# A change to a kernel

A Trainium2 kernel in raw Bass. Each change is traced through the code before it is run; then its result is given, and at the end why.

## The inputs

From the reference program:

~~~python
kernel_name = 'mk_decoder_preln_d2_seqx_r4_35be61'
~~~

The reference program's inputs, by name, type and shape:

~~~text
x: float32 [32, 128, 256]
ctx_1024: float32 [32, 128, 256]
mask_BxS2_bf1: bool [32, 128]
L0_attn_w_attn: float32 [768, 256]
L0_attn_b_attn: float32 [768]
L0_attn_w_proj: float32 [256, 256]
L0_attn_b_proj: float32 [256]
L0_attn_w_assign: float32 [64, 256]
L0_xattn_Wq: float32 [256, 256]
L0_xattn_bq: float32 [256]
L0_xattn_Wk: float32 [256, 256]
L0_xattn_bk: float32 [256]
L0_xattn_Wv: float32 [256, 256]
L0_xattn_bv: float32 [256]
L0_xattn_Wo: float32 [256, 256]
L0_xattn_bo: float32 [256]
L0_ffn_w_gate: float32 [1024, 256]
L0_ffn_w_up: float32 [1024, 256]
L0_ffn_w_down: float32 [256, 1024]
L1_attn_wq: float32 [256, 16, 16]
L1_attn_wk: float32 [256, 16, 16]
L1_attn_wv: float32 [256, 16, 16]
L1_attn_wo: float32 [256, 256]
L1_attn_omega: float32 [64, 16]
L1_attn_ln1_g: float32 [256]
L1_attn_ln1_b: float32 [256]
L1_attn_w1: float32 [256, 1024]
L1_attn_b1: float32 [1024]
L1_attn_w2: float32 [1024, 256]
L1_attn_b2: float32 [256]
L1_attn_ln2_g: float32 [256]
L1_attn_ln2_b: float32 [256]
L1_xattn_w_q: float32 [256, 256]
L1_xattn_w_k: float32 [256, 256]
L1_xattn_w_v: float32 [256, 256]
L1_xattn_w_o: float32 [256, 256]
L1_ffn_w1: float32 [8, 1024, 256]
L1_ffn_w2: float32 [8, 256, 512]
L1_ffn_router_w: float32 [8, 256]
~~~

## The kernel

This version passes the check below. Parts that the changes do not touch are left out, as marked.

~~~python
from contextlib import ExitStack
import numpy as np
import concourse.bass as bass
import concourse.mybir as mybir
F32 = mybir.dt.float32
BF16 = mybir.dt.bfloat16
U8 = mybir.dt.uint8
I32 = mybir.dt.int32
ALU = mybir.AluOpType
ACT = mybir.ActivationFunctionType
AX = mybir.AxisListType
P = 128
B, S, D = 32, 128, 256
CH = D // P
H, HD = 16, 16
HH = H // CH
VW = HD + 1
G = 4
GROUPS = B // G
UH = 4
UNITS = G * H // UH
NC = 32
GS = 64
KS = S + NC
KL = GS + NC
EPS = 1e-5
EPS_IN = 1e-6
ROUND = 1.5 * 2.0**23
MASK_FILL = -1e8
INNER = 1024
IC = INNER // P
# ... lines 32 to 37 stand in the diff
        self.sem = nc.alloc_semaphore(name)
        self.per_turn = per_turn
        if per_turn and start is None:
            nc.gpsimd.sem_inc(self.sem, per_turn)
    def at(self, r, k):
        return r * self.per_turn + k
class Ring:
    def __init__(self, ctx, nc, name, banks, jobs, skipped=None):
        self.banks = [ctx.enter_context(nc.psum_tensor(f"{name}_bank{b}", [P, 512], F32)) for b in range(banks)]
        self._filled = [nc.alloc_semaphore(f"{name}_filled{b}") for b in range(banks)]
        self._drained = [nc.alloc_semaphore(f"{name}_drained{b}") for b in range(banks)]
        self.place = {job: (i % banks, i // banks) for i, job in enumerate(jobs)}
        self.uses = [len(jobs[b::banks]) for b in range(banks)]
        skipped = len(jobs) if skipped is None else skipped
        for b in range(banks):
            for sem in (self._filled[b], self._drained[b]):
                nc.gpsimd.sem_inc(sem, len(range(b, skipped, banks)))
# ... lines 55 to 66 left out
def bc(ap, shape):
    return ap.to_broadcast(shape)
class Stream:
    def __init__(self, ctx, nc):
        def sb(n, s):
            return ctx.enter_context(nc.sbuf_tensor(n, s, F32))
        self.x = sb("stream", [P, B * D])
        self.mean = [sb(f"mean{i}", [P, B]) for i in range(2)]
        self.rstd = [sb(f"rstd{i}", [P, B]) for i in range(2)]
# ... lines 76 to 79 left out
def seq(r, t, width=D):
    return bass.ds(r * (G * width) + (t - G) * width, width)
def group(r, width):
    return bass.ds(r * (G * width) - G * width, G * width)
class Rows:
    def __init__(self, ctx, nc, name, dest, mean, rstd, eps):
        def sb(n, s):
            return ctx.enter_context(nc.sbuf_tensor(f"{name}_{n}", s, F32))
        self.dest, self.mean, self.rstd, self.eps = dest, mean, rstd, eps
        self.slot = sb("rows", [P, 2, D])
# ... lines 90 to 125 left out
class Region:
# ... lines 127 to 132 left out
    def take(self, *shape, dt=F32):
        per_word = 4 // np.dtype(mybir.dt.np(dt)).itemsize
        words = -(-int(np.prod(shape)) // per_word)
        assert self.taken + words <= self.raw.shape[1]
        flat = self.raw[:, self.taken:self.taken + words]
        self.taken += words
        if dt != F32:
            flat = flat.bitcast(dt)
        if len(shape) == 2:
            return flat.rearrange("p (a b) -> p a b", a=shape[0])
        return flat
class AttentionWeights:
    def __init__(self, nc, region, name, kind):
        self.name, self.kind = name, kind
# ... lines 147 to 160 left out
        self.loaded = Tally(nc, f"{name}_weights_loaded", 0)
        self.total = 16 * (4 + (4 if self.biased else 0) + (5 if self.own else 1) + (1 if kind == "masked" else 0))
# ... lines 163 to 185 left out
        self.loaded = Tally(nc, "bit_weights_loaded", 0)
# ... lines 187 to 191 left out
class PerformerWeights:
# ... lines 193 to 196 left out
        self.loaded = Tally(nc, "perf_weights_loaded", 0)
    def fetch(self, eng, io):
        for tile, key in ((self.wq, "wq"), (self.wk, "wk"), (self.wv, "wv"), (self.wo, "wo")):
            eng.dma_start(tile[:, :, :], io[f"perf_{key}"].rearrange("(c p) o -> p c o", p=P)).then_inc(self.loaded.sem, 16)
        eng.dma_start(self.omega[:, :], io["omega"]).then_inc(self.loaded.sem, 16)
        eng.dma_start(self.half_heads[:, :], io["half_heads"]).then_inc(self.loaded.sem, 16)
class MlpWeights:
    def __init__(self, nc, region):
        self.w1, self.w2, self.b1 = region.take(CH, INNER), region.take(IC, D), region.take(IC)
        self.g1, self.c1, self.g2, self.c2, self.b2 = (region.take(D) for _ in range(5))
        self.loaded = Tally(nc, "mlp_weights_loaded", 0)
    def fetch(self, eng, io):
        eng.dma_start(self.w1[:, :, :], io["mlp_w1"].rearrange("(c p) o -> p c o", p=P)).then_inc(self.loaded.sem, 16)
        eng.dma_start(self.w2[:, :, :], io["mlp_w2"].rearrange("(c p) o -> p c o", p=P)).then_inc(self.loaded.sem, 16)
        eng.dma_start(self.b1[:, :], io["mlp_b1"]).then_inc(self.loaded.sem, 16)
        for tile, key in ((self.g1, "ln1_g"), (self.c1, "ln1_b"), (self.g2, "ln2_g"), (self.c2, "ln2_b"), (self.b2, "b2")):
            eng.dma_start(tile[:, :], io[f"mlp_{key}"].partition_broadcast(P)).then_inc(self.loaded.sem, 16)
class RouterTables:
    def __init__(self, nc, region):
        self.router = region.take(CH, E)
# ... lines 217 to 228 stand in the diff
def load_phase(nc, st, io, ident, following):
    with ExitStack() as ctx:
        x_loaded = Tally(nc, "ld_x_loaded", 0)
        const_loaded = Tally(nc, "ld_const_loaded", 0)
        stats_ready = Tally(nc, "ld_stats_ready", 0)
        half_ready = Tally(nc, "ld_half_ready", 0)
        aggr_ready = Tally(nc, "ld_aggr_ready", 0)
        var_ready = Tally(nc, "ld_var_ready", 0)
        raw = ctx.enter_context(nc.sbuf_tensor("ld_raw", [P, B, 6], F32))
        mv = ctx.enter_context(nc.sbuf_tensor("ld_mv", [P, B, 2], F32))
        var = ctx.enter_context(nc.sbuf_tensor("ld_var", [P, B], F32))
        mhalf = ctx.enter_context(nc.sbuf_tensor("ld_mhalf", [P, B], F32))
        block = ctx.enter_context(nc.Block())
        @block.sync
        def _(sp):
            for q in range(4):
                n = B // 4
                sp.dma_start(st.x[:, q * n * D:(q + 1) * n * D].rearrange("p (n d) -> p n d", n=n),
                             io["x"].rearrange("(n p) d -> p n d", p=P)[:, q * n:(q + 1) * n, :]).then_inc(x_loaded.sem, 16)
            sp.dma_start(ident[:, :], io["ident"]).then_inc(const_loaded.sem, 16)
            sp.wait_ge(const_loaded.sem, 16)
        @block.scalar
        def _(act):
            following.fetch(act, io)
        @block.vector
        def _(dve):
            dve.wait_ge(x_loaded.sem, 64)
            for b in range(B):
                dve.bn_stats(raw[:, b, :], st.x[:, b * D:(b + 1) * D]).then_inc(stats_ready.sem, 1)
            dve.wait_ge(stats_ready.sem, B)
            for b in range(B):
                dve.bn_aggr(mv[:, b, :], raw[:, b, :]).then_inc(aggr_ready.sem, 1)
        @block.gpsimd
        def _(pool):
            pool.memset(mhalf[:, :], -0.5).then_inc(half_ready.sem, 1)
            pool.wait_ge(aggr_ready.sem, B)
            pool.tensor_copy(st.mean[0][:, :], mv[:, :, 0])
            pool.tensor_scalar(var[:, :], mv[:, :, 1], EPS, None, ALU.add).then_inc(var_ready.sem, 1)
            pool.wait_ge(var_ready.sem, 1)
            pool.wait_ge(half_ready.sem, 1)
            pool.tensor_tensor(st.rstd[0][:, :], var[:, :], mhalf[:, :], ALU.pow).then_inc(var_ready.sem, 1)
def attention_phase(nc, st, io, ident, name, kind, weights, following):
# ... lines 271 to 276 left out
    mean, rstd = st.mean[st.now], st.rstd[st.now]
# ... lines 278 to 286 left out
    with ExitStack() as ctx:
        def sb(n, s, dt=F32):
            return ctx.enter_context(nc.sbuf_tensor(f"{name}_{n}", s, dt))
        def tally(n, per, start=None):
            return Tally(nc, f"{name}_{n}", per, start)
        wq, wk, wv, wo, spread = weights.wq, weights.wk, weights.wv, weights.wo, weights.spread
        loaded, all_loaded = weights.loaded, weights.total
        if biased:
            bq, bk, bv, bo = weights.bq, weights.bk, weights.bv, weights.bo
        if own:
# ... lines 297 to 300 left out
            pair = sb("pair", [P, G * GS // 2])
# ... lines 302 to 311 left out
        xn = sb("xn", [P, G, D])
        xT = sb("xT", [P, CH, G, KC])
# ... lines 314 to 326 left out
        xn_ready = tally("xn_ready", G, 0)
# ... lines 328 to 338 left out
        rows = Rows(ctx, nc, name, st.x, mean_next, rstd_next, EPS)
# ... lines 340 to 343 left out
        block = ctx.enter_context(nc.Block())
        @block.sync
        def _(sp):
            if own:
                following.fetch(sp, io)
            else:
                context = io["ctx"].rearrange("(n p) d -> p n d", p=P)
                sp.dma_start(cin[:, :, :], context[:, 0:G, :]).then_inc(ctx_loaded.sem, 16)
                if kind == "masked":
                    sp.dma_start(mrow[:, :], io["mask"][1, :].partition_broadcast(P)).then_inc(ctx_loaded.sem, 16)
                following.fetch(sp, io)
                with sp.Fori(1, GROUPS, 1) as r:
                    sp.wait_ge(wide.filled(("cT", CH - 1)), wide.full(r - 1, ("cT", CH - 1)))
                    sp.dma_start(cin[:, :, :], context[:, bass.ds(r * G, G), :]).then_inc(ctx_loaded.sem, 16)
                    if kind == "masked":
                        sp.wait_ge(mask_ready.sem, mask_ready.at(r - 1, 1))
                        sp.dma_start(mrow[:, :].rearrange("p (a k) -> p a k", a=1),
                                     io["mask"][bass.ds(r + 1, 1), :].partition_broadcast(P)).then_inc(ctx_loaded.sem, 16)
# ... lines 362 to 404 left out
        def _(pe):
# ... lines 406 to 425 left out
            def prepare(r, part):
# ... lines 427 to 453 left out
                if own and part in (4, 5):
                    for t in range((part - 4) * 2, (part - 4) * 2 + 2):
                        pe.wait_ge(wide.drained(("v", t)), wide.free(r, ("v", t)))
                        for rows, at, n in ((0, 0, GS), (0, GS, GS), (GS, S, NC)):
                            col = D if at == GS else 0
# ... lines 459 to 470 left out
            def attend(r, more):
# ... lines 472 to 502 left out
                def values(u):
# ... lines 504 to 508 left out
                    for h in range(UH):
                        col = (g * UH + h) * VW
# ... lines 511 to 597 left out
        def _(dve):
# ... lines 599 to 606 left out
            def prepare_self(r, part):
                pairs = [P, G * GS // 2, 2]
                logits = wide.bank("logits")[:, 0:G * GS].rearrange("p (n k) -> p n k", k=2)
                e2, w2 = (a[:, :, :].rearrange("p t (n k) -> p (t n) k", k=2) for a in (expo, wts))
# ... lines 611 to 627 left out
                    dve.tensor_reduce(pair[:, :], e2, AX.X, ALU.add).then_inc(wide.drained("logits"), 1)
# ... lines 629 to 714 left out
def bitlinear_phase(nc, st, io, weights, following):
    mean, rstd = st.mean[st.now], st.rstd[st.now]
# ... lines 717 to 719 left out
    with ExitStack() as ctx:
        def sb(n, s, dt=F32):
            return ctx.enter_context(nc.sbuf_tensor(f"bit_{n}", s, dt))
        def tally(n, per, start=None):
# ... lines 724 to 726 left out
        rawf, identb, loaded = weights.raw, weights.identb, weights.loaded
# ... lines 728 to 730 left out
        xn = sb("xn", [P, G, D])
# ... lines 732 to 755 left out
        rows = Rows(ctx, nc, "bit", st.x, st.mean[st.now ^ 1], st.rstd[st.now ^ 1], EPS)
# ... lines 757 to 760 left out
        block = ctx.enter_context(nc.Block())
        @block.sync
        def _(sp):
            following.fetch(sp, io)
        @block.gpsimd
        def _(pool):
            rows.pool_start(pool)
            pool.memset(ones[:, :], 1.0).then_inc(ones_ready.sem, 1)
            pool.wait_ge(wstep.sem, 1)
            with pool.Fori(1, GROUPS + 1, 1) as r:
                for s in range(1, STEPS):
                    if s - 1 < G - 1:
                        t = s - 1
                        pool.wait_ge(hr_ready.sem, hr_ready.at(r, t + 1))
                        before = (r, ("hT", t - 2)) if t >= 2 else (r - 1, ("hT", t + 2))
                        pool.wait_ge(turned.filled(before[1]), turned.full(*before))
                        pool.tensor_tensor(hq[:, t % 2, :], h[:, t % 2, :], bc(round_col[:, :], [P, INNER]),
                                           ALU.subtract).then_inc(hq_ready.sem, 1)
                    if 0 <= s - 4 < G:
                        rows.store(pool, r, s - 4)
                rows.store_stats(pool, r)
        @block.tensor
        def _(pe):
# ... lines 784 to 788 left out
            def prepare(r):
# ... lines 790 to 792 left out
                for t in range(G):
                    for c in range(CH):
                        col = c * G * S + t * S
# ... lines 796 to 908 left out
                dve.tensor_scalar(xqT[:, :, :].rearrange("p c k -> p (c k)"), turned.bank("xT")[:, :].bitcast(BF16),
                                  127.0, -128.0, ALU.min, ALU.max).then_inc(turned.drained("xT"), 1)
# ... lines 911 to 974 left out
def performer_phase(nc, st, io, ident, y, weights, following):
    mean, rstd = st.mean[st.now], st.rstd[st.now]
# ... lines 977 to 983 left out
    with ExitStack() as ctx:
        def sb(n, s, dt=F32):
            return ctx.enter_context(nc.sbuf_tensor(f"perf_{n}", s, dt))
        def tally(n, per, start=None):
            return Tally(nc, f"perf_{n}", per, start)
        wq, wk, wv, wo, loaded = weights.wq, weights.wk, weights.wv, weights.wo, weights.loaded
        omega, half_heads = weights.omega, weights.half_heads
        floor = sb("floor", [P, 1])
        xn = sb("xn", [P, G, D])
        kept = sb("kept", [P, G, D])
        xT = sb("xT", [P, CH, G * S])
# ... lines 995 to 1006 left out
        xn_ready = tally("xn_ready", G, 0)
# ... lines 1008 to 1015 left out
        rows = Rows(ctx, nc, "perf", y, st.mean_in, st.rstd_in, EPS_IN)
# ... lines 1017 to 1020 left out
        block = ctx.enter_context(nc.Block())
        @block.sync
        def _(sp):
            following.fetch(sp, io)
        @block.gpsimd
        def _(pool):
            rows.pool_start(pool)
            pool.memset(v[:, :, :, HD:VW], 1.0).then_inc(const_ready.sem, 1)
            pool.memset(kv[:, :, :, :], 0.0).then_inc(const_ready.sem, 1)
            pool.memset(floor[:, :], 1e-6 * NF ** 0.5).then_inc(const_ready.sem, 1)
            pool.wait_ge(const_ready.sem, 3)
            with pool.Fori(1, GROUPS + 1, 1) as r:
                for s in range(STEPS):
                    if s < UNITS:
                        pool.wait_ge(ex_ready.sem, ex_ready.at(r, s + 1))
                        flat = f[:, s % FS, :, :].rearrange("p h m -> p (h m)")
                        pool.tensor_tensor(flat, flat, bc(floor[:, :], [P, HH * NF]), ALU.add).then_inc(f_ready.sem, 1)
                    if s >= 12 and (s - 12) % 4 == 0 and (s - 12) // 4 < G:
                        t = (s - 12) // 4
                        rows.store(pool, r, t)
                rows.store_stats(pool, r)
        @block.tensor
        def _(pe):
# ... lines 1044 to 1051 left out
            def prepare(r, part):
# ... lines 1053 to 1075 left out
                if part == 4:
                    pe.wait_ge(square_ready.sem, square_ready.at(r, 2 * CH))
                    pe.wait_ge(wide.drained("squares"), wide.free(r, "squares"))
                    for t in range(G):
                        for w in range(2):
                            for c in range(CH):
                                col = (t * 2 + w) * H + c * HH
# ... lines 1083 to 1085 left out
            def attend(r, more):
# ... lines 1087 to 1094 left out
                def use(u):
# ... lines 1096 to 1103 left out
                    for j in range(4):
                        pair = c * 4 + j
# ... lines 1106 to 1113 left out
                def combine(u):
# ... lines 1115 to 1120 left out
                    for j in range(4):
                        pair = c * 4 + j
# ... lines 1123 to 1272 left out
def mlp_phase(nc, st, io, ident, y, weights, following):
    wide = [("hT", k) for k in range(IC)] + [("xT", c) for c in range(CH)]
    with ExitStack() as ctx:
        def sb(n, s, dt=F32):
            return ctx.enter_context(nc.sbuf_tensor(f"mlp_{n}", s, dt))
        def tally(n, per, start=None):
            return Tally(nc, f"mlp_{n}", per, start)
        w1, w2, b1, loaded = weights.w1, weights.w2, weights.b1, weights.loaded
# ... lines 1281 to 1297 left out
        rows = Rows(ctx, nc, "mlp", st.x, st.mean[st.now ^ 1], st.rstd[st.now ^ 1], EPS)
        hid = Ring(ctx, nc, "mlp_hid", 4, wide, skipped=IC)
        outs = Ring(ctx, nc, "mlp_outs", 4, list(range(G)))
        block = ctx.enter_context(nc.Block())
        @block.sync
        def _(sp):
            following.fetch(sp, io)
# ... lines 1305 to 1377 left out
        def _(dve):
# ... lines 1379 to 1392 left out
            def layer(r, more):
# ... lines 1394 to 1413 left out
                for t in range(G):
                    rows.wait_slot(dve, r, t)
                    dve.tensor_tensor(rows.slot[:, t % 2, :], st.x[:, seq(r, t)], z[:, t, :], ALU.add).then_inc(x_ready.sem, 1)
                    rows.take_stats(dve, r, t, x_ready.sem, x_ready.at(r, t + 1))
# ... lines 1418 to 1422 left out
class Tile:
    def __init__(self, r, c):
        self.number = r * 2 + c
        self.slot = c % 2
        self.use = r + c // 2
        self.exists = isinstance(r, int) is False or 0 <= c < TILES
HEAD = 5
def tile_steps(eng, step, tail):
    for c in range(HEAD):
        step(0, c)
    with eng.Fori(1, (TILES - HEAD) // 2 + 1, 1) as r:
        for j in range(2):
            step(r, HEAD - 2 + j)
    for c in range(TILES, TILES + tail):
# ... lines 1437 to 1463 stand in the diff
            def _(dve):
                def turn(r):
# ... lines 1466 to 1475 stand in the diff
            @block.gpsimd
            def _(pool):
                pool.wait_ge(zero_stored.sem, 16)
                def turn(r):
                    for k in range(2):
                        pool.wait_ge(zero_stored.sem, 16)
                        wait_count(pool, sent[k].sem, sent[k].at(r, -2 * G * 16))
                        pool.tensor_copy(index[:, k, :].rearrange("p (t w) -> p t w", w=2),
                                         place[:, bass.ds(r * (2 * G) + (k - 2) * G, G), :]).then_inc(index_ready[k].sem, 1)
                        pool.wait_ge(zero_stored.sem, 16)
                        pool.wait_ge(index_ready[k].sem, index_ready[k].at(r, 0))
                        pool.wait_ge(xn_ready[k].sem, xn_ready[k].at(r, 0))
                        for t in range(G):
# ... lines 1489 to 1552 stand in the diff
            return ctx.enter_context(nc.sbuf_tensor(f"route_{n}", s, dt))
        router, loaded = tables.router, tables.loaded
        xn, xT = sb("xn", [P, 2, G, D]), sb("xT", [P, 2, CH, G * S])
        zero_ready = Tally(nc, "route_zero_ready", 0)
        xn_ready = [Tally(nc, f"route_xn_ready{k}", G) for k in range(2)]
        turned = Ring(ctx, nc, "route_turned", 4, [(k, c) for k in range(2) for c in range(CH)])
        ring = Ring(ctx, nc, "route_logits", 2, list(range(2)))
# ... lines 1560 to 1567 stand in the diff
                sp.dma_start(w2[:, :].rearrange("p (e c o) -> p e c o", e=E, c=EC)[:, e],
# ... lines 1569 to 1578 stand in the diff
                        pe.wait_ge(turned.drained((k, c)), turned.free(r, (k, c)))
                        for t in range(G):
                            pe.wait_ge(xn_ready[k].sem, xn_ready[k].at(r, t + 1))
                            mm = pe.transpose(turned.bank((k, c))[:, t * P:(t + 1) * P], xn[:, k, t, c * P:(c + 1) * P], ident[:, :])
                        mm.then_inc(turned.filled((k, c)), 1)
                for k in range(2):
# ... lines 1585 to 1593 left out
        def _(act):
            with act.Fori(1, GROUPS // 2 + 1, 1) as r:
                for k in range(2):
                    for c in range(CH):
                        act.wait_ge(turned.filled((k, c)), turned.full(r, (k, c)))
                        act.wait_ge(ring.filled(k), ring.free(r, k))
                        act.copy(xT[:, k, c, :], turned.bank((k, c))[:, :]).then_inc(turned.drained((k, c)), 1)
        @block.vector
        def _(dve):
            with dve.Fori(1, GROUPS // 2 + 1, 1) as r:
                for k in range(2):
                    g = r * 2 + (k - 1)
                    for t in range(G):
                        dve.tensor_scalar(xn[:, k, t, :], st.x[:, seq(g, t)], mean[:, seq(g, t, 1)],
                                          rstd[:, seq(g, t, 1)], ALU.subtract, ALU.mult).then_inc(xn_ready[k].sem, 1)
                for k in range(2):
                    g = r * 2 + (k - 1)
                    dve.wait_ge(ring.filled(k), ring.full(r, k))
                    dve.tensor_scalar(logits[:, group(g, E)], ring.bank(k)[:, 0:G * E], 1.0, None, ALU.mult).then_inc(ring.drained(k), 1)
def sort_stage(nc, logits, tables, weight, place, owner):
    with ExitStack() as ctx:
        def sb(n, s, dt=F32):
            return ctx.enter_context(nc.sbuf_tensor(f"sort_{n}", s, dt))
        PAD = B // 2
        EPAD = E // 2
        earlier, tile_no, before, loaded = tables.earlier, tables.tile_no, tables.before, tables.loaded
        ones = sb("ones", [P, P], BF16)
        chosen = sb("chosen", [P, B * E], BF16)
        top, total, recip = sb("top", [P, B]), sb("total", [P, B]), sb("recip", [P, B])
# ... lines 1623 to 1626 left out
        run = [sb(f"run{i}", [P, PAD + B, E]) for i in range(2)]
        need = [sb(f"need{i}", [P, EPAD + E]) for i in range(2)]
        base = sb("base", [P, E])
        slot = sb("slot", [P, B, E])
# ... lines 1631 to 1636 left out
        chosen_ready, counted = Tally(nc, "sort_chosen_ready", 0), Tally(nc, "sort_counted", 0)
        step = Tally(nc, "sort_step", 0)
        before_bank = ctx.enter_context(nc.psum_tensor("sort_before_bank", [P, 512], F32))
        total_bank = ctx.enter_context(nc.psum_tensor("sort_total_bank", [P, 512], F32))
        block = ctx.enter_context(nc.Block())
        @block.gpsimd
        def _(pool):
            pool.memset(ones[:, :], 1.0).then_inc(cleared.sem, 1)
            for i in range(2):
                pool.memset(run[i][:, 0:PAD, :], 0.0).then_inc(cleared.sem, 1)
# ... lines 1647 to 1653 stand in the diff
            pe.matmul(total_bank[:, 0:B * E], ones[:, :], chosen[:, :], start=True, stop=True).then_inc(counted.sem, 1)
        @block.scalar
        def _(act):
            act.wait_ge(route_step.sem, 2)
            act.activation(prob[:, :, :], prob[:, :, :], ACT.Exp).then_inc(exp_ready.sem, 1)
        @block.vector
        def _(dve):
            each = logits[:, :].rearrange("p (b e) -> p b e", e=E)
            dve.tensor_reduce(top[:, :], each, AX.X, ALU.max).then_inc(route_step.sem, 1)
            dve.wait_ge(route_step.sem, 1)
            dve.tensor_tensor(prob[:, :, :], each, bc(top[:, :, None], [P, B, E]), ALU.subtract).then_inc(route_step.sem, 1)
            dve.wait_ge(exp_ready.sem, 1)
            dve.tensor_reduce(total[:, :], prob[:, :, :], AX.X, ALU.add).then_inc(route_step.sem, 1)
            dve.wait_ge(route_step.sem, 3)
# ... lines 1668 to 1674 stand in the diff
            dve.tensor_tensor(tied[:, :, :, :], other, this, ALU.is_equal).then_inc(route_step.sem, 1)
            flat_above, flat_tied = (a[:, :, :, :].rearrange("p t i j -> p t (i j)") for a in (above, tied))
            dve.wait_ge(route_step.sem, 7)
            dve.tensor_tensor(flat_tied, flat_tied, bc(before[:, :, :], [P, B, E * E]), ALU.mult).then_inc(route_step.sem, 1)
            dve.wait_ge(route_step.sem, 8)
# ... lines 1680 to 1688 left out
            for w in range(2):
                dve.scalar_tensor_tensor(kept_prob[w][:, :, :], rank[:, :, :], float(w), prob[:, :, :],
                                         ALU.is_equal, ALU.mult).then_inc(route_step.sem, 1)
# ... lines 1692 to 1712 left out
            for reach in (1, 2, 4):
                dve.wait_ge(step.sem, n)
                dve.tensor_tensor(need[1 - at][:, EPAD:], need[at][:, EPAD:], need[at][:, EPAD - reach:EPAD + E - reach],
                                  ALU.add).then_inc(step.sem, 1)
                at, n = 1 - at, n + 1
            dve.wait_ge(step.sem, n)
            dve.tensor_scalar(base[:, :], need[at][:, EPAD - 1:EPAD + E - 1], float(P), None, ALU.mult).then_inc(step.sem, 1)
            dve.tensor_tensor(slot[:, :, :], before_bank[:, 0:B * E].rearrange("p (b e) -> p b e", e=E),
                              run_end[:, PAD - 1:PAD + B - 1, :], ALU.add).then_inc(step.sem, 1)
            dve.tensor_tensor(reached[:, :, :], bc(tile_no[:, :, None], [P, TILES, E]),
                              bc(need[at][:, None, EPAD:], [P, TILES, E]), ALU.is_ge).then_inc(step.sem, 1)
            dve.wait_ge(step.sem, n + 3)
            dve.tensor_tensor(slot[:, :, :], slot[:, :, :], bc(base[:, None, :], [P, B, E]), ALU.add).then_inc(step.sem, 1)
            dve.tensor_reduce(count[:, :], reached[:, :, :], AX.X, ALU.add).then_inc(step.sem, 1)
            dve.wait_ge(step.sem, n + 5)
            for w in range(2):
                dve.tensor_tensor(mine[w][:, :, :].rearrange("p b e -> p (b e)"), slot[:, :, :].rearrange("p b e -> p (b e)"),
                                  flag[w][:, :], ALU.mult).then_inc(step.sem, 1)
            dve.tensor_scalar(owner[:, :], count[0:1, :], float(E - 1), None, ALU.min)
            dve.wait_ge(step.sem, n + 7)
            for w in range(2):
# ... lines 1734 to 1740 stand in the diff
        def bank(n):
# ... lines 1742 to 1756 stand in the diff
            def step(r, c):
# ... lines 1758 to 1771 stand in the diff
                t = Tile(r, c)
                if t.exists:
                    pe.wait_ge(x_loaded[t.slot], (t.use + 1) * 16)
                    wait_count(pe, x_kept, t.number)
                    for k in range(CH):
                        mm = pe.transpose(xT_bank[:, k * P:(k + 1) * P], xr[:, t.slot, k * P:(k + 1) * P], ident[:, :])
                    mm.then_inc(x_turned, 1)
                t = Tile(r, c - 1)
                if t.exists:
                    e = pe.value_load(owner[0:1, bass.ds(t.number, 1)], min_val=0, max_val=E - 1)
                    pe.wait_ge(x_kept, t.number + 1)
                    for banks, col, full, drained in ((gate_bank, 0, gate_full, silu_ready), (up_bank, EI, up_full, y_ready)):
                        wait_count(pe, drained, t.number - 1)
                        for k in range(CH):
                            mm = pe.matmul(banks[t.slot][:, :], xT[:, t.slot, k * P:(k + 1) * P],
                                           w1[:, bass.ds(e * W1 + (k * 2 * EI + col), EI)], start=(k == 0), stop=(k == CH - 1))
                        mm.then_inc(full, 1)
                t = Tile(r, c - 2)
                if t.exists:
                    pe.wait_ge(y_ready, t.number + 1)
                    wait_count(pe, y_kept, t.number)
                    for k in range(EC):
                        mm = pe.transpose(yT_bank[:, k * P:(k + 1) * P], y[:, t.slot, k * P:(k + 1) * P], ident[:, :])
                    mm.then_inc(y_turned, 1)
                t = Tile(r, c - 3)
# ... lines 1797 to 1803 stand in the diff
                    mm.then_inc(res_full, 1)
            pe.wait_ge(w_loaded.sem, 16 * 2 * E)
            tile_steps(pe, step, 3)
        @block.scalar
        def _(act):
            def step(r, c):
                t = Tile(r, c)
                if t.exists:
                    act.wait_ge(x_turned, t.number + 1)
                    wait_count(act, up_full, t.number - 1)
                    act.copy(xT[:, t.slot, :], xT_bank[:, 0:CH * P]).then_inc(x_kept, 1)
                t = Tile(r, c - 1)
                if t.exists:
                    act.wait_ge(gate_full, t.number + 1)
                    wait_count(act, y_ready, t.number - 1)
                    act.activation(sg[:, t.slot, :], gate_bank[t.slot][:, :], ACT.Silu).then_inc(silu_ready, 1)
                t = Tile(r, c - 2)
                if t.exists:
                    act.wait_ge(y_turned, t.number + 1)
                    wait_count(act, res_full, t.number - 1)
                    act.copy(yT[:, t.slot, :], yT_bank[:, :]).then_inc(y_kept, 1)
            tile_steps(act, step, 2)
        @block.vector
        def _(dve):
            def step(r, c):
                t = Tile(r, c - 1)
                if t.exists:
                    dve.wait_ge(up_full, t.number + 1)
# ... lines 1832 to 1842 stand in the diff
        ident = ctx.enter_context(nc.sbuf_tensor("ident", [P, P], F32))
        st = Stream(ctx, nc)
        even = Region(ctx, nc, "weights_even", 3 * CH * INNER + P // 2)
        odd = Region(ctx, nc, "weights_odd", 4 * CH * D + 3 * D)
        w_self = AttentionWeights(nc, even.restart(), "self", "self")
# ... lines 1848 to 1852 left out
        tables = RouterTables(nc, even.restart())
# ... lines 1854 to 1868 left out
        block = ctx.enter_context(nc.Block())
        @block.sync
        def _(sp):
            sp.dma_start(out.rearrange("(n p) d -> p n d", p=P), st.x[:, :].rearrange("p (n d) -> p n d", n=B)).then_inc(stored.sem, 16)
            sp.wait_ge(stored.sem, 16)
def tables():
# ... lines 1875 to 1882 left out
    rows = np.tile(rot, (HH, 1))
# ... lines 1884 to 1891 left out
    parts, rest = np.zeros((P, 1), np.float32), np.float64(-MASK_FILL)
    for i in range(3):
        parts[i] = np.float32(np.float64(rest).astype(bf16))
        rest -= np.float64(parts[i, 0])
    assert rest == 0
    return {
        "ident": np.eye(P, dtype=np.float32),
        "identb": np.eye(P, dtype=np.float32).astype(bf16),
# ... lines 1900 to 1905 stand in the diff
def chunked(vec):
    return vec.reshape(-1, P).T
def layout(a):
    swap = np.arange(D).reshape(-1, 2)[:, ::-1].reshape(-1)
    io = dict(tables())
    io["x"] = a["x"].reshape(B * S, D)
    io["ctx"] = a["ctx_1024"].reshape(B * S, D)
    mask = a["mask_BxS2_bf1"].reshape(GROUPS, G * S).view(np.uint8)
    io["mask"] = np.concatenate([mask[:1], mask])
# ... lines 1915 to 1939 left out
def kernel(**inputs):
# ... lines 1941 to 1944 left out
    io = {n: nc.dram_tensor(f"in_{n}", v.shape, mybir.dt.from_np(v.dtype), kind="ExternalInput").ap()
          for n, v in arrays.items()}
    out = nc.dram_tensor("out_0", (B * S, D), F32, kind="ExternalOutput").ap()
    program(nc, io, out)
    got = run_bass_kernel_spmd(nc, [{f"in_{n}": v for n, v in arrays.items()}], core_ids=[0])
    return got.results[0]["out_0"].reshape(B, S, D)
~~~

## The check

Each version is built for the chip and then run in the instruction-level simulator with its race detector on. The run must end, and the outputs must be finite and agree with the reference within bounds. A version can fail by a data race, a semaphore race, a deadlock, NaN or inf, wrong values, a read of memory that it has not written, or a refusal by the build. The simulator fills memory that was never written with NaN and refuses most reads of bytes that still belong to an earlier tile.

## Change 1, to the kernel above

~~~diff
--- before.py
+++ after.py
@@ -32,6 +32,7 @@
 NF = 64
 E, EI = 8, 512
 EC = EI // P
+ROW = D + 2
 TILES = (2 * B * S + E * (P - 1)) // P
 class Tally:
     def __init__(self, nc, name, per_turn, start=None):
@@ -217,12 +218,17 @@
         self.earlier = region.take(P, dt=BF16)
         self.tile_no = region.take(TILES)
         self.before = region.take(1, E * E)
+        self.home = region.take(2 * B)
+        self.spare = region.take(TILES)
         self.loaded = Tally(nc, "moe_tables_loaded", 0)
+        self.total = 16 * 6
     def fetch(self, eng, io):
         eng.dma_start(self.router[:, :, :], io["router"].rearrange("(c p) e -> p c e", p=P)).then_inc(self.loaded.sem, 16)
         eng.dma_start(self.earlier[:, :], io["earlier"]).then_inc(self.loaded.sem, 16)
         eng.dma_start(self.tile_no[:, :], io["tile_no"]).then_inc(self.loaded.sem, 16)
         eng.dma_start(self.before[:, 0, :], io["before"]).then_inc(self.loaded.sem, 16)
+        eng.dma_start(self.home[:, :], io["home"]).then_inc(self.loaded.sem, 16)
+        eng.dma_start(self.spare[:, :], io["spare"]).then_inc(self.loaded.sem, 16)
 def wait_count(eng, sem, count):
     if not isinstance(count, int) or count > 0:
         eng.wait_ge(sem, count)
@@ -1437,27 +1443,28 @@
         step(0, c)
 def experts_phase(nc, st, io, ident, out, tables):
     mean, rstd = st.mean[st.now], st.rstd[st.now]
-    slot_x = nc.dram_tensor("slot_x", (TILES * P, D), F32, kind="Internal").ap()
-    slot_y = nc.dram_tensor("slot_y", (TILES * P, D), F32, kind="Internal").ap()
+    slot_x = nc.dram_tensor("slot_x", (TILES * P, ROW), F32, kind="Internal").ap()
+    pair = nc.dram_tensor("pair", (2 * B * S + TILES * P, D), F32, kind="Internal").ap()
     W1, W2 = CH * 2 * EI, EC * D
     with ExitStack() as ctx:
         def keep(n, s, dt=F32):
             return ctx.enter_context(nc.sbuf_tensor(f"moe_{n}", s, dt))
         w1, w2 = keep("w1", [P, E * W1]), keep("w2", [P, E * W2])
         logits = keep("logits", [P, B * E])
-        zero = keep("zero", [P, 1, D])
+        unused = keep("unused", [P, 1, ROW])
         weight = [keep(f"weight{w}", [P, B]) for w in range(2)]
         place = keep("place", [P, B, 2], I32)
         owner = keep("owner", [1, TILES], I32)
         w_loaded = Tally(nc, "moe_weights_loaded", 0)
         zero_stored = Tally(nc, "moe_zero_stored", 0)
-        route_stage(nc, st, io, ident, logits, tables, zero, w1, w2, w_loaded, slot_x, zero_stored)
+        route_stage(nc, st, io, ident, logits, tables, unused, w1, w2, w_loaded, slot_x, zero_stored)
         sort_stage(nc, logits, tables, weight, place, owner)
         with ExitStack() as ctx2:
-            xn = ctx2.enter_context(nc.sbuf_tensor("scatter_xn", [P, 2, G, D], F32))
+            xn = ctx2.enter_context(nc.sbuf_tensor("scatter_xn", [P, 2, G, 2, ROW], F32))
             index = ctx2.enter_context(nc.sbuf_tensor("scatter_index", [P, 2, 2 * G], I32))
             xn_ready = [Tally(nc, f"scatter_xn_ready{k}", 1, 0) for k in range(2)]
             index_ready = [Tally(nc, f"scatter_index_ready{k}", 1, 0) for k in range(2)]
+            row_step = Tally(nc, "scatter_row_step", 4 * (G + 2))
             sent = [Tally(nc, f"scatter_sent{k}", 2 * G * 16, 0) for k in range(2)]
             block = ctx2.enter_context(nc.Block())
             @block.vector
@@ -1466,10 +1473,16 @@
                     for k in range(2):
                         g = r * 2 + (k - 1)
                         wait_count(dve, sent[k].sem, sent[k].at(r, -2 * G * 16))
-                        for t in range(G):
-                            norm = dve.tensor_scalar(xn[:, k, t, :], st.x[:, seq(g, t)], mean[:, seq(g, t, 1)],
-                                                     rstd[:, seq(g, t, 1)], ALU.subtract, ALU.mult)
-                        norm.then_inc(xn_ready[k].sem, 1)
+                        for w in range(2):
+                            for t in range(G):
+                                dve.tensor_scalar(xn[:, k, t, w, 0:D], st.x[:, seq(g, t)], mean[:, seq(g, t, 1)],
+                                                  rstd[:, seq(g, t, 1)], ALU.subtract, ALU.mult).then_inc(row_step.sem, 1)
+                            dve.tensor_scalar(xn[:, k, :, w, D], tables.home[:, bass.ds(g * G + (w * B - G), G)], 1.0, None,
+                                              ALU.mult).then_inc(row_step.sem, 1)
+                            dve.tensor_scalar(xn[:, k, :, w, D + 1], weight[w][:, group(g, 1)], 1.0, None,
+                                              ALU.mult).then_inc(row_step.sem, 1)
+                        dve.wait_ge(row_step.sem, row_step.at(r, (k + 1) * 2 * (G + 2)))
+                        dve.sem_inc(xn_ready[k].sem, 1)
                 turn(1)
                 with dve.Fori(2, GROUPS // 2 + 1, 1) as r:
                     turn(r)
@@ -1489,64 +1502,48 @@
                             for w in range(2):
                                 col = 2 * t + w
                                 pool.indirect_dma_start(slot_x, bass.IndirectOffsetOnAxis(index[:, k, col:col + 1], 0),
-                                                        xn[:, k, t, :], None).then_inc(sent[k].sem, 16)
+                                                        xn[:, k, t, w, :], None).then_inc(sent[k].sem, 16)
                 turn(1)
                 with pool.Fori(2, GROUPS // 2 + 1, 1) as r:
                     turn(r)
                 for k in range(2):
                     pool.wait_ge(sent[k].sem, sent[k].at(GROUPS // 2, 0))
-        tiles_stage(nc, ident, w1, w2, W1, W2, owner, w_loaded, slot_x, slot_y)
+        tiles_stage(nc, ident, w1, w2, W1, W2, owner, w_loaded, slot_x, pair, tables)
         with ExitStack() as ctx2:
-            got = [ctx2.enter_context(nc.sbuf_tensor(f"gather_got{w}", [P, 2, G, D], F32)) for w in range(2)]
-            index = ctx2.enter_context(nc.sbuf_tensor("gather_index", [P, 2, 2 * G], I32))
-            index_ready = [Tally(nc, f"gather_index_ready{k}", 1, 0) for k in range(2)]
-            arrived = [Tally(nc, f"gather_arrived{k}", 2 * G * 16, 0) for k in range(2)]
-            first_added = [Tally(nc, f"gather_first_added{k}", G) for k in range(2)]
-            added = [Tally(nc, f"gather_added{k}", 1) for k in range(2)]
+            res = ctx2.enter_context(nc.sbuf_tensor("sum_res", [P, 2, 2, G * D], F32))
+            arrived = [Tally(nc, f"sum_arrived{k}", 32, 0) for k in range(2)]
+            first_added = [Tally(nc, f"sum_first_added{k}", 1) for k in range(2)]
+            added = [Tally(nc, f"sum_added{k}", 1) for k in range(2)]
             out_stored = Tally(nc, "out_stored", 0)
             block = ctx2.enter_context(nc.Block())
-            @block.gpsimd
-            def _(pool):
-                with pool.Fori(1, GROUPS // 2 + 1, 1) as r:
+            @block.sync
+            def _(sp):
+                rows = pair.rearrange("(n p) d -> p n d", p=P)
+                with sp.Fori(1, GROUPS // 2 + 1, 1) as r:
                     for k in range(2):
-                        pool.wait_ge(zero_stored.sem, 16)
-                        pool.wait_ge(added[k].sem, added[k].at(r, 0))
-                        pool.tensor_copy(index[:, k, :].rearrange("p (t w) -> p t w", w=2),
-                                         place[:, bass.ds(r * (2 * G) + (k - 2) * G, G), :]).then_inc(index_ready[k].sem, 1)
-                        pool.wait_ge(zero_stored.sem, 16)
-                        pool.wait_ge(index_ready[k].sem, index_ready[k].at(r, 0))
-                        for t in range(G):
-                            for w in range(2):
-                                col = 2 * t + w
-                                pool.indirect_dma_start(got[w][:, k, t, :], None, slot_y,
-                                                        bass.IndirectOffsetOnAxis(index[:, k, col:col + 1], 0)).then_inc(arrived[k].sem, 16)
+                        sp.wait_ge(added[k].sem, added[k].at(r, 0))
+                        for w in range(2):
+                            sp.dma_start(res[:, k, w, :].rearrange("p (n d) -> p n d", d=D),
+                                         rows[:, bass.ds(r * (2 * G) + (w * B + (k - 2) * G), G), :]).then_inc(arrived[k].sem, 16)
             @block.vector
             def _(dve):
                 with dve.Fori(1, GROUPS // 2 + 1, 1) as r:
                     for k in range(2):
-                        g = r * 2 + (k - 1)
+                        here = st.x[:, group(r * 2 + (k - 1), D)]
                         dve.wait_ge(arrived[k].sem, arrived[k].at(r, 0))
-                        for w in range(2):
-                            for t in range(G):
-                                if w == 1:
-                                    dve.wait_ge(first_added[k].sem, first_added[k].at(r, t + 1))
-                                here = st.x[:, seq(g, t)]
-                                add = dve.scalar_tensor_tensor(here, got[w][:, k, t, :], weight[w][:, seq(g, t, 1)], here,
-                                                               ALU.mult, ALU.add)
-                                if w == 0:
-                                    add.then_inc(first_added[k].sem, 1)
-                        add.then_inc(added[k].sem, 1)
-            @block.sync
-            def _(sp):
+                        dve.tensor_tensor(here, here, res[:, k, 0, :], ALU.add).then_inc(first_added[k].sem, 1)
+                        dve.wait_ge(first_added[k].sem, first_added[k].at(r, 1))
+                        dve.tensor_tensor(here, here, res[:, k, 1, :], ALU.add).then_inc(added[k].sem, 1)
+            @block.scalar
+            def _(act):
                 rows = out.rearrange("(n p) d -> p n d", p=P)
-                with sp.Fori(1, GROUPS // 2 + 1, 1) as r:
+                with act.Fori(1, GROUPS // 2 + 1, 1) as r:
                     for k in range(2):
-                        g = r * 2 + (k - 1)
-                        sp.wait_ge(added[k].sem, added[k].at(r, 1))
-                        sp.dma_start(rows[:, bass.ds(r * (2 * G) + (k - 2) * G, G), :],
-                                     st.x[:, group(g, D)].rearrange("p (n d) -> p n d", d=D)).then_inc(out_stored.sem, 16)
-                sp.wait_ge(out_stored.sem, 16 * GROUPS)
-def route_stage(nc, st, io, ident, logits, tables, zero, w1, w2, w_loaded, slot_x, zero_stored):
+                        act.wait_ge(added[k].sem, added[k].at(r, 1))
+                        act.dma_start(rows[:, bass.ds(r * (2 * G) + (k - 2) * G, G), :],
+                                      st.x[:, group(r * 2 + (k - 1), D)].rearrange("p (n d) -> p n d", d=D)).then_inc(out_stored.sem, 16)
+                act.wait_ge(out_stored.sem, 16 * GROUPS)
+def route_stage(nc, st, io, ident, logits, tables, unused, w1, w2, w_loaded, slot_x, zero_stored):
     mean, rstd = st.mean[st.now], st.rstd[st.now]
     with ExitStack() as ctx:
         def sb(n, s, dt=F32):
@@ -1560,8 +1557,8 @@
         block = ctx.enter_context(nc.Block())
         @block.sync
         def _(sp):
-            sp.wait_ge(zero_ready.sem, 1)
-            sp.dma_start(slot_x.rearrange("(n p) d -> p n d", p=P), bc(zero[:, :, :], [P, TILES, D])).then_inc(zero_stored.sem, 16)
+            sp.wait_ge(zero_ready.sem, 2)
+            sp.dma_start(slot_x.rearrange("(n p) d -> p n d", p=P), bc(unused[:, :, :], [P, TILES, ROW])).then_inc(zero_stored.sem, 16)
             for e in range(E):
                 sp.dma_start(w1[:, :].rearrange("p (e c o) -> p e c o", e=E, c=CH)[:, e],
                              io["moe_w1"][e].rearrange("(c p) o -> p c o", p=P)).then_inc(w_loaded.sem, 16)
@@ -1569,10 +1566,12 @@
                              io["moe_w2"][e].rearrange("(c p) o -> p c o", p=P)).then_inc(w_loaded.sem, 16)
         @block.gpsimd
         def _(pool):
-            pool.memset(zero[:, :, :], 0.0).then_inc(zero_ready.sem, 1)
+            pool.memset(unused[:, :, :], 0.0).then_inc(zero_ready.sem, 1)
+            pool.wait_ge(zero_ready.sem, 1)
+            pool.memset(unused[:, 0, D:D + 1], float(2 * B * S + TILES * P)).then_inc(zero_ready.sem, 1)
         @block.tensor
         def _(pe):
-            pe.wait_ge(loaded.sem, 64)
+            pe.wait_ge(loaded.sem, tables.total)
             with pe.Fori(1, GROUPS // 2 + 1, 1) as r:
                 for k in range(2):
                     for c in range(CH):
@@ -1647,7 +1646,7 @@
                 pool.memset(need[i][:, 0:EPAD], 0.0).then_inc(cleared.sem, 1)
         @block.tensor
         def _(pe):
-            pe.wait_ge(loaded.sem, 64)
+            pe.wait_ge(loaded.sem, tables.total)
             pe.wait_ge(cleared.sem, 5)
             pe.wait_ge(chosen_ready.sem, 1)
             pe.matmul(before_bank[:, 0:B * E], earlier[:, :], chosen[:, :], start=True, stop=True).then_inc(counted.sem, 1)
@@ -1668,7 +1667,7 @@
             dve.reciprocal(recip[:, :], total[:, :]).then_inc(route_step.sem, 1)
             dve.wait_ge(route_step.sem, 4)
             dve.tensor_tensor(prob[:, :, :], prob[:, :, :], bc(recip[:, :, None], [P, B, E]), ALU.mult).then_inc(route_step.sem, 1)
-            dve.wait_ge(loaded.sem, 64)
+            dve.wait_ge(loaded.sem, tables.total)
             dve.wait_ge(route_step.sem, 5)
             other, this = (bc(a, [P, B, E, E]) for a in (prob[:, :, None, :], prob[:, :, :, None]))
             dve.tensor_tensor(above[:, :, :, :], other, this, ALU.is_gt).then_inc(route_step.sem, 1)
@@ -1734,7 +1733,7 @@
                 dve.tensor_reduce(position[:, w, :], mine[w][:, :, :], AX.X, ALU.add).then_inc(step.sem, 1)
             dve.wait_ge(step.sem, n + 9)
             dve.tensor_copy(place[:, :, :].rearrange("p b w -> p w b"), position[:, :, :])
-def tiles_stage(nc, ident, w1, w2, W1, W2, owner, w_loaded, slot_x, slot_y):
+def tiles_stage(nc, ident, w1, w2, W1, W2, owner, w_loaded, slot_x, pair, tables):
     with ExitStack() as ctx:
         def sb(n, s, dt=F32):
             return ctx.enter_context(nc.sbuf_tensor(f"tile_{n}", s, dt))
@@ -1742,15 +1741,19 @@
             return ctx.enter_context(nc.psum_tensor(f"tile_{n}_bank", [P, 512], F32))
         def signal(n):
             return nc.alloc_semaphore(f"tile_{n}")
-        xr, xT = sb("rows", [P, 2, D]), sb("xT", [P, 2, CH * P])
+        xr, xT = sb("rows", [P, 2, ROW]), sb("xT", [P, 2, CH * P])
+        tag = sb("tag", [P, 2, 2])
+        home, weight = sb("home", [P, 2], I32), sb("weight", [P, 2])
         sg, y, yT = sb("silu", [P, 2, EI]), sb("y", [P, 2, EI]), sb("yT", [P, 2, EI])
         res = sb("result", [P, 2, D])
         xT_bank, yT_bank = bank("xT"), bank("yT")
         gate_bank, up_bank, res_bank = ([bank(f"{n}{s}") for s in range(2)] for n in ("gate", "up", "res"))
         x_turned, x_kept, gate_full, up_full = signal("x_turned"), signal("x_kept"), signal("gate_full"), signal("up_full")
         silu_ready, y_ready, y_turned, y_kept = signal("silu_ready"), signal("y_ready"), signal("y_turned"), signal("y_kept")
-        res_full, res_kept = signal("res_full"), signal("res_kept")
-        x_loaded, res_stored = ([signal(f"{n}{s}") for s in range(2)] for n in ("x_loaded", "res_stored"))
+        res_full = signal("res_full")
+        tag_kept, home_ready, weight_ready = signal("tag_kept"), signal("home_ready"), signal("weight_ready")
+        res_kept = [signal(f"res_kept{s}") for s in range(2)]
+        x_loaded, res_sent = ([signal(f"{n}{s}") for s in range(2)] for n in ("x_loaded", "res_sent"))
         block = ctx.enter_context(nc.Block())
         @block.sync
         def _(sp):
@@ -1758,14 +1761,22 @@
                 t = Tile(r, c)
                 if t.exists:
                     wait_count(sp, x_turned, t.number - 1)
+                    wait_count(sp, tag_kept, t.number - 1)
                     sp.dma_start(xr[:, t.slot, :], slot_x[bass.ds(t.number * P, P), :]).then_inc(x_loaded[t.slot], 16)
-                t = Tile(r, c - 5)
+            tile_steps(sp, step, 0)
+        @block.gpsimd
+        def _(pool):
+            pool.wait_ge(w_loaded.sem, 16 * 2 * E)
+            def step(r, c):
+                t = Tile(r, c - HEAD)
                 if t.exists:
-                    sp.wait_ge(res_kept, t.number + 1)
-                    sp.dma_start(slot_y[bass.ds(t.number * P, P), :], res[:, t.slot, :]).then_inc(res_stored[t.slot], 16)
-            tile_steps(sp, step, 5)
+                    pool.wait_ge(w_loaded.sem, 16 * 2 * E)
+                    pool.wait_ge(res_kept[t.slot], r + ((c - HEAD) // 2 + 1))
+                    pool.indirect_dma_start(pair, bass.IndirectOffsetOnAxis(home[:, t.slot:t.slot + 1], 0),
+                                            res[:, t.slot, :], None).then_inc(res_sent[t.slot], 16)
+            tile_steps(pool, step, HEAD)
             for s in range(2):
-                sp.wait_ge(res_stored[s], 16 * len(range(s, TILES, 2)))
+                pool.wait_ge(res_sent[s], 16 * len(range(s, TILES, 2)))
         @block.tensor
         def _(pe):
             def step(r, c):
@@ -1797,7 +1808,7 @@
                 if t.exists:
                     e = pe.value_load(owner[0:1, bass.ds(t.number, 1)], min_val=0, max_val=E - 1)
                     pe.wait_ge(y_kept, t.number + 1)
-                    wait_count(pe, res_kept, t.number - 1)
+                    wait_count(pe, res_kept[t.slot], t.use)
                     for k in range(EC):
                         mm = pe.matmul(res_bank[t.slot][:, 0:D], yT[:, t.slot, k * P:(k + 1) * P],
                                        w2[:, bass.ds(e * W2 + k * D, D)], start=(k == 0), stop=(k == EC - 1))
@@ -1832,11 +1843,27 @@
                     dve.wait_ge(silu_ready, t.number + 1)
                     wait_count(dve, y_turned, t.number - 1)
                     dve.tensor_tensor(y[:, t.slot, :], sg[:, t.slot, :], up_bank[t.slot][:, :], ALU.mult).then_inc(y_ready, 1)
+                t = Tile(r, c - 2)
+                if t.exists:
+                    wait_count(dve, res_sent[t.slot], t.use * 16)
+                    dve.wait_ge(tag_kept, t.number + 1)
+                    dve.tensor_tensor(home[:, t.slot:t.slot + 1], tag[:, t.slot, 0:1],
+                                      tables.spare[:, bass.ds(t.number, 1)], ALU.min).then_inc(home_ready, 1)
+                    dve.tensor_copy(weight[:, t.slot:t.slot + 1], tag[:, t.slot, 1:2]).then_inc(weight_ready, 1)
+                t = Tile(r, c)
+                if t.exists:
+                    dve.wait_ge(x_loaded[t.slot], (t.use + 1) * 16)
+                    wait_count(dve, home_ready, t.number - 1)
+                    wait_count(dve, weight_ready, t.number - 1)
+                    dve.tensor_copy(tag[:, t.slot, :], xr[:, t.slot, D:ROW]).then_inc(tag_kept, 1)
                 t = Tile(r, c - 3)
                 if t.exists:
                     dve.wait_ge(res_full, t.number + 1)
-                    wait_count(dve, res_stored[t.slot], t.use * 16)
-                    dve.tensor_copy(res[:, t.slot, :], res_bank[t.slot][:, 0:D]).then_inc(res_kept, 1)
+                    dve.wait_ge(home_ready, t.number + 1)
+                    dve.wait_ge(weight_ready, t.number + 1)
+                    wait_count(dve, res_sent[t.slot], t.use * 16)
+                    dve.tensor_scalar(res[:, t.slot, :], res_bank[t.slot][:, 0:D], weight[:, t.slot:t.slot + 1], None,
+                                      ALU.mult).then_inc(res_kept[t.slot], 1)
             tile_steps(dve, step, 3)
 def program(nc, io, out, phases=(0, 6)):
     with ExitStack() as ctx:
@@ -1900,6 +1927,8 @@
         "rot_q": rows[:, q_pos], "rot_k": rot_k, "heads": heads, "parts": parts,
         "half_heads": 0.5 * heads, "before": np.tile(np.tril(np.ones((E, E), np.float32), -1).reshape(1, -1), (P, 1)),
         "earlier": np.triu(np.ones((P, P), np.float32), 1).astype(bf16),
+        "home": np.arange(2 * B, dtype=np.float32) * S + np.arange(P, dtype=np.float32)[:, None],
+        "spare": np.arange(TILES, dtype=np.float32) * P + np.arange(P, dtype=np.float32)[:, None] + 2 * B * S,
         "tile_no": np.tile(np.arange(TILES, dtype=np.float32), (P, 1)),
         "causal": np.where(seen > 0, 0.0, -1e30).astype(bf16),
     }
~~~

### Trace

1. Hunks in order.
 - Constant `ROW = D + 2` = 258.
 - `RouterTables`: adds `home` (64 words) and `spare` (TILES words); `total = 96`; two more DMAs.
 - `experts_phase`: `slot_x` widened to ROW; `slot_y` replaced by `pair`; `zero` becomes `unused`; scatter `xn` becomes [P,2,G,2,ROW]; new `row_step`.
 - Scatter DVE and Pool: two copies per token, with home and weight columns.
 - Final stage: the gather gives way to plain SP loads into `sum_res`, two DVE adds and stores from Activation.
 - Route: fill value, `zero_ready` now 2, `loaded` waits at 96.
 - Sort: `loaded` waits at 96.
 - Tiles: `tag`, `home`, `weight`; per-slot `res_kept`, `res_sent`; Pool scatter into `pair`.
 - Host tables `home` and `spare`.

2. Constants. TILES = (8192 + 1016)//128 = 71. `pair` has 8192 + 9088 = 17280 rows. Host `home` is [128,64] with n*128+p, covering 0..8191. `spare` is [128,71] with 8192+n*128+p, covering 8192..17279. All are float32 and exact below 2^24. The region takes 16+64+71+64+64+71 = 350 of 6208 words. Six DMAs of 16 make 96, matching `total`.

3. Are unused slots sent out of bounds or to repeated rows? The fill puts 17280 in column D. `ALU.min` with `spare` gives 8192+number*128+p, unique and at most 17279. A real row has home ≤ 8191, below every spare value, so the min keeps it. The skill page on DMA asks for unique indices within one scatter; both kinds are unique.

4. Fill. Pool clears all of `unused`, waits `zero_ready` 1, then writes column D and increments to 2. SP waits 2 before the broadcast store. The two overlapping memsets are ordered by that wait. The weight column stays 0 and the row stays 0, so the unused results are finite.

5. Scatter `row_step`: preset 24, `at(r,k)=24r+k`. Each k adds 2*(4+2)=12. At r=1, k=0, value 36 and wait 36; k=1, value 48 and wait 48. At r=4, k=1, the wait is 120 and the value is 24+96=120. `dve.sem_inc(xn_ready[k].sem, 1)` is a sequencer action; can it fire while the writes are in flight? The preceding `dve.wait_ge(row_step.sem, ...)` needs every engine-attached increment, so no. `xn_ready[k]` becomes r, and Pool waits `at(r,0)` = r.

6. Scatter indices. `home[:, ds(g*G + (w*B-G), G)]` at r=1,k=0: g=1, offset 0 for w=0, 32 for w=1. At r=4,k=1: g=8, offsets 28 and 60, ends 32 and 64. The weight slice uses `group(g,1)`, offset 0..28. All 258 columns of xn are written before sending. Reuse: `sent[k]` ≥ 128(r-1), matched by eight DMAs of 16 per turn. Tables: DVE waited `loaded` 96 in the sort stage, before the first read of `home` or `spare`.

7. Tiles loop. Head c=0..4, body r=1..33 with c=3,4 (numbers 5..70), then the tail. SP tail 0 loads up to 70. Pool uses c-5: in the body numbers 2r-2 and 2r-1, i.e. 0..65; tail c=71..75 gives 66..70. All 71 are sent once. Its wait `r + ((c - HEAD)//2 + 1)`: r=1,c=3 gives 1 on slot 0 for tile 0; r=33,c=4 gives 33 for tile 65, which is the 33rd on slot 1; tail c=75 gives 36 for tile 70. Final waits are 576 and 560, for 36 and 35 DMAs.

8. Row buffer `xr`. DVE is a new reader (columns D:ROW). SP loading tile n waits `x_turned` and `tag_kept` ≥ n-1, so both readers of tile n-2 are done. Both waiters on `x_loaded[slot]` have therefore passed before the next increment there.

9. `tag`. At DVE step c, home and weight of c-2 are issued, then tag of c waits `home_ready` and `weight_ready` ≥ c-1. That counts tile c-2, the last user of the slot. In the other direction, home of tile n waits `tag_kept` ≥ n+1. For c=0,1 the counts are ≤ 0 and skipped, with no earlier user.

10. `home`, `weight`, `res`. Could home of tile n overwrite an index still read by the scatter of n-2? It waits `res_sent[slot]` ≥ use*16: tile 2 use 1, 16; body r=1 tile 3 (c-2=1), use 1, 16. That scatter followed `res_kept`, whose instruction read the weight, so weight is free too. The `res` write waits `home_ready` and `weight_ready` ≥ n+1 and the same `res_sent`. Pool's `res_kept` wait therefore orders it after the index write as well.

11. PE on `res_bank[slot]`: wait `res_kept[slot]` ≥ use. Tile 2 waits 1, tile 3 waits 1, tile 70 waits 35. This matches the old number-1 condition per slot.

12. Deadlock? DVE step c waits x_loaded(c), which needs x_turned(c-2) from PE step c-2 and tag_kept(c-2) from DVE step c-2. It waits res_sent of tile c-4, which needs res_kept from DVE step c-1. The res of c-3 waits PE step c, which needs y_ready(c-2) from DVE step c-1, gate/up drained by tile c-3, and y_kept(c-3). res_sent(c-5) comes from DVE step c-2. Within PE step c, the transpose of c needs only SP and `x_kept`. Every edge points backwards, or to work that precedes it, so no cycle forms. DVE tail 3 finishes tile 70 at c=73.

13. Operand legality. The min reads two [P,1] fp32 SBUF operands and writes int32, with the conversion on an exact integer. The result op reads one PSUM input with a [P,1] fp32 scalar; a pointer scalar is allowed. Both SBUF inputs start at partition 0. Pool touches only SBUF and DRAM.

14. Final stage. `arrived[k]` 32r with two DMAs of 16 per turn: the full total is awaited, so no partial count can satisfy it. SP waits `added[k]` ≥ r (preset 1, so the first trip passes). `first_added` preset 1, wait r+1. The second add, in place, waits for the first. Source blocks at r=1: w=0,k=0 is 0..3; w=1,k=1 is 36..39; at r=4,k=1,w=1 it ends at 64. All 8192 of those rows were scattered and awaited. The store waits `added` r+1 and Activation ends at 128, eight stores. The value is x + w0*y0 + w1*y1, as before.

15. Removed waits. The gather's index waits went with the gather; SP's `res_stored` waits are replaced by `res_sent`. Space: scatter xn grows from 8192 to 16512 B, still below the tile stage's roughly 18.5 KB, which grows by 48 B; the final stage keeps 16384 B. Semaphores grow by 4+1-2 = 3. The total cannot be formed, since many allocations are left out. The lines placing the MLP weights are left out too.

16. Weighing. No fault was found. The riskiest new access is the Pool scatter reading `home` and `res`. It is closed by `pool.wait_ge(res_kept[t.slot], ...)` on one side and `wait_count(dve, res_sent[t.slot], t.use * 16)` on the other. What remains is the unseen resource totals. The forecast is that the version should pass.

Verdict before the run: it passes the check (chance of passing: 87 in 100).

### Result

The version passed the check.

## Why change 1 passed

A near version failed with a data race:

~~~text
RaceCondition: Single-core race (core 0)
WRITE(pair) without proper synchronization with prior op WRITE(pair) that updates tile_res_sent1 to 560, but this WRITE only waited on tile_res_sent1 >= 544 since its last clear or decrement (36 increments before that are not counted). Both are SDMA packets (numbered per (queue, engine) ring, over the whole run, in the order their producers registered them): prior is packet #133 on SWDGE queue 0 (qPoolDynamic) engine 0; current is packet #134 on SWDGE queue 0 (qPoolDynamic) engine 0: same ring (engine 0), but no packet from #133 up to (not including) #134 carries DMB or WB, and a bit on the la [cut]
[cut]
~~~

From that version to this one (the hunks that bear on the fault; 2 others are left out):

~~~diff
--- before.py
+++ after.py
@@ -220,5 +220,5 @@
         self.before = region.take(1, E * E)
         self.home = region.take(2 * B)
-        self.spare = region.take(1)
+        self.spare = region.take(TILES)
         self.loaded = Tally(nc, "moe_tables_loaded", 0)
         self.total = 16 * 6
@@ -1445,5 +1445,5 @@
     mean, rstd = st.mean[st.now], st.rstd[st.now]
     slot_x = nc.dram_tensor("slot_x", (TILES * P, ROW), F32, kind="Internal").ap()
-    pair = nc.dram_tensor("pair", (2 * B * S + P, D), F32, kind="Internal").ap()
+    pair = nc.dram_tensor("pair", (2 * B * S + TILES * P, D), F32, kind="Internal").ap()
     W1, W2 = CH * 2 * EI, EC * D
     with ExitStack() as ctx:
@@ -1569,6 +1569,5 @@
             pool.memset(unused[:, :, :], 0.0).then_inc(zero_ready.sem, 1)
             pool.wait_ge(zero_ready.sem, 1)
-            pool.wait_ge(loaded.sem, tables.total)
-            pool.tensor_copy(unused[:, 0, D:D + 1], tables.spare[:, :]).then_inc(zero_ready.sem, 1)
+            pool.memset(unused[:, 0, D:D + 1], float(2 * B * S + TILES * P)).then_inc(zero_ready.sem, 1)
         @block.tensor
         def _(pe):
@@ -1849,5 +1848,6 @@
                     wait_count(dve, res_sent[t.slot], t.use * 16)
                     dve.wait_ge(tag_kept, t.number + 1)
-                    dve.tensor_copy(home[:, t.slot:t.slot + 1], tag[:, t.slot, 0:1]).then_inc(home_ready, 1)
+                    dve.tensor_tensor(home[:, t.slot:t.slot + 1], tag[:, t.slot, 0:1],
+                                      tables.spare[:, bass.ds(t.number, 1)], ALU.min).then_inc(home_ready, 1)
                     dve.tensor_copy(weight[:, t.slot:t.slot + 1], tag[:, t.slot, 1:2]).then_inc(weight_ready, 1)
                 t = Tile(r, c)
@@ -1929,5 +1929,5 @@
         "earlier": np.triu(np.ones((P, P), np.float32), 1).astype(bf16),
         "home": np.arange(2 * B, dtype=np.float32) * S + np.arange(P, dtype=np.float32)[:, None],
-        "spare": np.arange(P, dtype=np.float32)[:, None] + 2 * B * S,
+        "spare": np.arange(TILES, dtype=np.float32) * P + np.arange(P, dtype=np.float32)[:, None] + 2 * B * S,
         "tile_no": np.tile(np.arange(TILES, dtype=np.float32), (P, 1)),
         "causal": np.where(seen > 0, 0.0, -1e30).astype(bf16),
~~~

The easiest place to break is the set of unused expert slots. Every tile sends 128 rows into `pair`, and tiles follow each other on the Pool queue, with the scatters of the last two tiles, 69 and 70, possibly in flight together. Pool's `res_kept[t.slot]` wait names the same slot only; for tile 70, whose `res` has no `home` of a next tile before it, the wait does not show that the other slot's latest scatter has landed.

In the near version an unused slot carried the `spare` value 8192 + p with no tile number, so partly or wholly unused tiles could name the same rows. Its message fits: `tile_res_sent1` reaches 560 = 35 × 16, which is tile 69, the last on slot 1. The later write knew only 544 = 34 × 16, the count that tile 69's own `res` write had waited for. The later write is likely tile 70 on slot 0.

Here `ALU.min` with `tables.spare[:, bass.ds(t.number, 1)]` turns the fill 17280 into 8192 + number·128 + p. Tile 69 gets from 17024, tile 70 from 17152, and `pair` has 17280 rows. Real rows stay at or below 8191, each used once. So no two scatters share a row and need no order.

The deciding rule is in the message and the Trainium skill's page "DMA: Bandwidth & Descriptors": the same ring does not order two DMAs' writes. The final stage never reads rows from 8192 up, so the near version's collision would likely not harm the output on a chip (not run).

The trace in hindsight. The forecast was right. Step 3 decided it: "unique and at most 17279" is the substance of its index count, and 8192 + 70·128 + 127 = 17279 confirms it. It used uniqueness only against repeats within one scatter and did not say that the scatters of tiles 69 and 70 are unordered, which is what the near version broke on. Step 16 named the reuse of `home` and `res` as the main risk instead. Step 15 left space and the semaphore total open because allocations are left out; the pass settles both for the build.

To carry over. When scatters from alternating buffers may be in flight together, check that their destination rows are disjoint across DMAs as well as within one, padding rows included, since a wait on one slot's semaphore need not cover the other slot's latest scatter.
